# A change to a kernel

A Trainium2 kernel in raw Bass. Each change is traced through the code before it is run; then its result is given, and at the end why.

## The inputs

From the reference program:

~~~python
kernel_name = 'mk_gnn_resnorm_d4_gnn_r16_58fa3b'
~~~

The reference program's inputs, by name, type and shape:

~~~text
x: float32 [6250, 128]
src: int32 [100000]
dst: int32 [100000]
edge_weight: float32 [100000]
L0_gnn_W1: float32 [128, 128]
L0_gnn_b1: float32 [128]
L0_gnn_W2: float32 [128, 128]
L0_gnn_b2: float32 [128]
L0_gnn_W3: float32 [128, 128]
L0_gnn_b3: float32 [128]
L1_gnn_Wl: float32 [128, 128]
L1_gnn_bl: float32 [128]
L1_gnn_Wr: float32 [128, 128]
L1_gnn_br: float32 [128]
L1_gnn_We: float32 [1, 128]
L1_gnn_att: float32 [4, 32]
L1_gnn_bias: float32 [128]
L2_gnn_Wl1: float32 [128, 256]
L2_gnn_bl1: float32 [256]
L2_gnn_Wr1: float32 [128, 256]
L2_gnn_Wl2: float32 [256, 128]
L2_gnn_bl2: float32 [128]
L2_gnn_Wr2: float32 [256, 128]
L3_gnn_W1: float32 [128, 128]
L3_gnn_b1: float32 [128]
L3_gnn_W2: float32 [128, 128]
L3_gnn_b2: float32 [128]
~~~

## The kernel

This version passes the check below. Parts that the changes do not touch are left out, as marked.

~~~python
from contextlib import ExitStack
import concourse.bass as bass
from concourse import mybir
ALU = mybir.AluOpType
ACT = mybir.ActivationFunctionType
AX = mybir.AxisListType
F32 = mybir.dt.float32
I32 = mybir.dt.int32
U32 = mybir.dt.uint32
I16 = mybir.dt.int16
H16 = mybir.dt.float16
BF = mybir.dt.bfloat16
R32 = mybir.dt.float32r
P = 128
U = 8
RING = 4
EPS = 1e-5
FAR = 1 << 20
BIG = 1e30
FIRST = (13, 13, 12, 8, 4)
SWEEPS = (13, 13, 12, 12)
BACKS = (13, 12, 12, 12)
SPLIT = 6
MOST = 7
HALVES = 5
QUEUE = 5
TURN = 4
PIECE = 56
RECORD = PIECE + PIECE // 2
THEN = 10
WIDTH = 1024
def build(nc, x, src, dst, edge_weight, W1, b1, W2, b2, W3, b3, gWl, gbl, gWr, gbr, gWe, gatt, gbias,
          sWl1, sbl1, sWr1, sWl2, sbl2, sWr2, mW1, mb1, mW2, mb2, out):
    N, D = x.shape
    E = src.shape[0]
    H, HC = gatt.shape
    TILES = -(-N // P)
    CT = TILES + 1
    NC = CT * P
    CHUNKS = -(-E // P)
    VISITS = -(-(CHUNKS + TILES - 1) // (U * RING)) * U * RING
    GROUPS = VISITS // U
    ROUNDS = GROUPS // RING
    VT = -(-VISITS // P)
    COLS = -(-E // (P * 16)) * 16
    EPAD = COLS * P
    CH2 = EPAD // P
    NPAD = TILES * P
    NODES_LAST = N - (TILES - 1) * P
    TW = TILES * P
    VP = VT * P
    STEPS = COLS // U
    PIECES = COLS // PIECE
    HALF = COLS // 2
    DUMP = P * COLS
    ROWQ = NC // 256
    assert D == P and CH2 == COLS and CH2 >= CHUNKS and N + P - 1 <= NC and COLS <= WIDTH and STEPS % 2 == 0
    assert ROWQ * 256 == NC and DUMP % 256 == 0 and NPAD < 8191 and NC <= 8192 and COLS <= 2048
    assert sum(FIRST) == CT and sum(SWEEPS) == CT and sum(BACKS) == TILES and COLS % PIECE == 0
    ctx = ExitStack()
    with ctx:
        def sb(name, shape, dt=F32):
            return ctx.enter_context(nc.sbuf_tensor(name, shape, dt))
        def pb(name, shape, dt=F32):
            return ctx.enter_context(nc.psum_tensor(name, shape, dt))
        def sem(name):
            return ctx.enter_context(nc.semaphore(name))
        def dram(name, shape, dt=F32):
            return nc.dram_tensor(name, shape, dt, kind="Internal").ap()
        tab = [dram(f"tab{k}", (NPAD, D)) for k in range(3)]
        edge_key = dram("edge_key", (CH2, P), I32)
        edge_oth = dram("edge_oth", (CH2, P), I32)
        edge_w = dram("edge_w", (CH2, P))
        ends_sum = dram("ends_sum", (NPAD, D))
        gathered = dram("gathered", (VISITS // U * P, U * D))
        cells = dram("cells", (DUMP + NPAD * NC, 1), H16)
        cells_b = dram("cells_b", (DUMP + CT * P * NC, 1), H16)
        listed = [dram(f"listed{k}", (P * PIECES, RECORD), I32) for k in range(2)]
        adj_b = cells_b[DUMP:DUMP + CT * P * NC, :].rearrange("(n c) o -> n (c o)", c=NC)
        adj = cells[DUMP:DUMP + NPAD * NC, :].rearrange("(n c) o -> n (c o)", c=NC)
        ident = sb("ident", [P, P])
        ones = sb("ones", [P, P])
        zeros = sb("zeros", [P, P])
        epsb = sb("epsb", [P, 1])
        pcol = sb("pcol", [P, 2])
        iota_f = sb("iota_f", [P, P])
        vcol_i = sb("vcol_i", [P, VT], I32)
        vcol = sb("vcol", [P, VT])
        X = sb("X", [P, TILES, D])
        Z = sb("Z", [P, TILES, D])
        V = sb("V", [P, CT, D])
        EXT = H + H + 1
        GW = D + EXT
        ACROSS = U + 1
        EXT0 = -(-(TILES + ACROSS - 1) * GW // 64) * 64
        QB = 2 * 7 * P
        HALFAT = CT * 2 * P
        WIDEN = QUEUE * MOST * P
        BIGW = max(EXT0 + VISITS * EXT, 2 * TW, HALFAT + HALVES * SWEEPS[0] * P // 2)
        big_at = -(-nc.sbuf_base // 32) * 32
        big = sb("big", [P, BIGW])
        WORKW = max(WIDEN + 2 * QB, 4 * U * P + RING * U * GW)
        work_at = -(-nc.sbuf_base // 32) * 32
        work = sb("work", [P, WORKW])
        rows2 = nc.alloc_sbuf_tensor_at("rows2", [P, CT, 2 * D], R32, offset=big_at)
        wides = nc.alloc_sbuf_tensor_at("wides", [P, QUEUE, MOST * P], R32, offset=work_at)
        identr = sb("identr", [P, P], R32)
        queue_i = sb("queue_i", [P, 2, RECORD], I32)
        idxA = sb("idxA", [P, VP], I32)
        relA = sb("relA", [P, VP])
        wA = sb("wA", [P, VP])
        tile_rows = sb("tile_rows", [64, VP], I32)
        tiles_row, slots_row = tile_rows[0:1, :], tile_rows[32:33, :]
        tvT = sb("tvT", [VT, P], I32)
        lst = sb("lst", [P, 40])
        stage = sb("stage", [P, RING * U], I32)
        W = sb("W", [P, 15, D])
        bcol = sb("bcol", [P, 2])
        brow = sb("brow", [P, 11, D])
        degin = sb("degin", [P, TILES])
        dinv = sb("dinv", [P, TILES])
        degout = sb("degout", [P, TILES])
        dinv2 = sb("dinv2", [P, TILES])
        hasin = sb("hasin", [P, TILES])
        stat = sb("stat", [P, 3, TILES])
        nn = sb("nn", [P, 2, CT])
        nodei = sb("nodei", [P, CT], I32)
        cnt16 = sb("cnt16", [P, CT], H16)
        unit16 = sb("unit16", [P, 2], H16)
        ready_i = sb("ready_i", [1, 4 + PIECES], I32)
        banks = pb("banks", [P, 8, 512])
        ps = banks[:, 0:4, :].rearrange("p (h b) (u f) -> p h (b u) f", h=2, f=P)
        pm = banks[:, 4:8, :].rearrange("p (h b) n -> p h (b n)", h=2)
        s_const = sem("s_const")
        s_chain = sem("s_chain")
        s_go = sem("s_go")
        s_pe = sem("s_pe")
        s_ev = [sem("s_ev0"), sem("s_ev1")]
        s_edges = sem("s_edges")
        s_tail = sem("s_tail")
        s_list = sem("s_list")
        s_first = sem("s_first")
        s_rows = sem("s_rows")
        s_tv = sem("s_tv")
        s_xin = sem("s_xin")
        s_w = sem("s_w")
        s_coh = sem("s_coh")
        s_cmm = sem("s_cmm")
        s_cols = sem("s_cols")
        s_root = sem("s_root")
        s_sort = sem("s_sort")
        s_none = sem("s_none")
        s_zero = [sem(f"s_zero{w}") for w in range(len(FIRST))]
        s_zeroed = sem("s_zeroed")
        s_scat = [[sem(f"s_scat{k}_{j}") for j in range(2)] for k in range(2)]
        s_written = sem("s_written")
        s_half = [sem(f"s_half{j}") for j in range(HALVES)]
        s_widea = sem("s_widea")
        s_wided = sem("s_wided")
        s_used = sem("s_used")
        s_flata = sem("s_flata")
        s_flatd = sem("s_flatd")
        s_over = sem("s_over")
        s_sumsa = sem("s_sumsa")
        s_sumsd = sem("s_sumsd")
        s_q = sem("s_q")
        s_src = sem("s_src")
        s_hi = sem("s_hi")
        s_hp = sem("s_hp")
        s_zero_b = sem("s_zero_b")
        s_kept = [sem(f"s_kept{k}") for k in range(2)]
        s_queue = [[sem(f"s_queue{k}_{j}") for j in range(2)] for k in range(2)]
        s_xcol = [sem(f"s_xcol{j}") for j in range(8)]
        s_up = sem("s_up")
        s_tab = sem("s_tab")
        s_cols_in = [sem(f"s_cols_in{n}") for n in range(7)]
        s_mean = sem("s_mean")
        s_square = sem("s_square")
        s_staged = sem("s_staged")
        s_pass = sem("s_pass")
        s_gath = [sem(f"s_gath{j}") for j in range(RING)]
        s_store = [sem(f"s_store{j}") for j in range(RING)]
        s_back = [sem(f"s_back{j}") for j in range(RING)]
        s_xlback = sem("s_xlback")
        s_oh = sem("s_oh")
        s_mm = sem("s_mm")
        s_add = sem("s_add")
        s_oT = sem("s_oT")
        s_oTc = sem("s_oTc")
        s_p1 = sem("s_p1")
        s_exp = sem("s_exp")
        s_msgs = sem("s_msgs")
        s_sum = sem("s_sum")
        s_clear = sem("s_clear")
        s_out = sem("s_out")
        s_blank = sem("s_blank")
        s_both = sem("s_both")
        s_kept_sum = sem("s_kept_sum")
        block = ctx.enter_context(nc.Block())
        Zf, Vf = [t[:, :, :].rearrange("p t f -> p (t f)") for t in (Z, V)]
        Zi, Vi, bigi = Zf.bitcast(I32), Vf.bitcast(I32), big[:, :].bitcast(I32)
        half = lambda a, n: a.bitcast(H16)[:, 0:n]
        chi, clo = [half(big[:, k * HALF:(k + 1) * HALF], COLS) for k in range(2)]
        at = 6 * HALF
        iota8 = big[:, at:at + P * U // 2].bitcast(H16).rearrange("p (n u) -> p n u", u=U)
        at += P * U // 2
        chunk_no = big[:, at:at + COLS]
        at += COLS
        assert at <= TW
        dst_far, src_any, src_far = [bigi[:, TW + k * COLS:TW + (k + 1) * COLS] for k in range(3)]
        w_row = big[:, TW + 3 * COLS:TW + 4 * COLS]
        records = [bigi[:, TW + 4 * COLS + k * PIECES * RECORD:TW + 4 * COLS + (k + 1) * PIECES * RECORD] for k in range(2)]
        cell_i, cell_b = [a.rearrange("p (b n) -> p b n", n=RECORD)[:, :, 0:PIECE] for a in records]
        assert TW + 4 * COLS + 2 * PIECES * RECORD <= HALFAT
        dump_i = bigi[:, HALFAT:HALFAT + COLS]
        pieces = lambda a: a.rearrange("p (b n) -> p b n", n=PIECE)
        none16 = work[:, 2048:2048 + NC // 2].bitcast(H16)
        tz = [Zf[:, k * COLS:(k + 1) * COLS] for k in range(8)]
        tzi = [Zi[:, k * COLS:(k + 1) * COLS] for k in range(8)]
        iota_i = Zi[:, 7 * COLS:7 * COLS + P]
        keys = [Vf[:, k * WIDTH:(k + 1) * WIDTH] for k in range(2)]
        same, onesw, alike, rowf = [Vf[:, 2 * WIDTH + 800 * k:2 * WIDTH + 800 * k + COLS + 1] for k in range(4)]
        firsts_i, upto, firsts_s = tzi[5][0:1, :], tz[6], tzi[6][0:1, :]
        rows = Vf[:, 0:3 * VP].rearrange("p (a g e) -> p g a e", a=3, g=VT)
        rowsi = Vi[:, 0:3 * VP].rearrange("p (a g e) -> p g a e", a=3, g=VT)
        relR = Vf[:, 3 * VP:4 * VP].rearrange("p (g e) -> p g e", g=VT)
# ... lines 227 to 239 left out
        OC = V
# ... lines 241 to 244 left out
        Y = big[:, TW:2 * TW].rearrange("p (t f) -> p t f", f=D)
# ... lines 246 to 275 left out
        def pmv(h, n=7):
            return pm[:, h, 0:n * P].rearrange("p (t f) -> p t f", f=P)
        BT = 7
        NB = TILES // BT
        assert NB * BT == TILES
        HC_N = -(-TW // 512)
        chunk_of_batch = lambda n: -(-(n + 1) * BT * P // 512) - 1
        HIDDEN = []
        for c in range(HC_N + 1):
            if c < HC_N:
                HIDDEN += [f"hidden {c} {a}" for a in range(2)]
            HIDDEN += [f"p {n}" for n in range(NB) if chunk_of_batch(n) == c - 1]
        def staggered(first, second):
            names = []
            for n in range(NB + 1):
                names += [f"{first} {n}"] * (n < NB) + [f"{second} {n - 1}"] * (n > 0)
            return names
        ORDER = ["ready", "broadcast A", "tvA", "relA", "idxA", "weights", "lanes", "degrees", "turn mW"]
# ... lines 294 to 303 left out
        BATCH = {name: n for n, name in enumerate(ORDER)}
        GO = ["sources", "cells", "marks", "cuts", "firsts A", "cvA", "tvT A", "rows A", "lanes", "counted columns", "degrees",
              "carry sources", "carries", "carried", "largest", "shifted", "self shifted", "nodes"]
        def go(name):
            return GO.index(name) + 1
        UP = ["x1", "x_l", "x2", "x3", "h3", "x4"]
        TABLES = ["x_l", "x3", "h3"]
        def up(name, n=NB - 1):
            return UP.index(name) * NB + n + 1
        def stored(name):
            return (TABLES.index(name) + 1) * NB * 16
        PASSES = 5
        SPLITS = [NB] * PASSES + [NB + 1] * 2
        def split_no(k, n):
            return sum(SPLITS[:k]) + n
        def split_tiles(n):
            return slice(n * BT, min((n + 1) * BT, CT))
        BACK = range(PASSES, PASSES + 2)
        def sweeps_of(k):
            return BACKS if k in BACK else FIRST if k == 0 else SWEEPS
        def depth(k):
            return CT if k in BACK else TILES
        def first_tile(k, w):
            return sum(sweeps_of(k)[:w])
        OTHER = PASSES - 1
        def of_scalar(k, w):
            tiles = sweeps_of(k)[w]
            return (min(SPLIT, tiles // 2), tiles) if k == OTHER else (0, min(SPLIT, tiles // 2))
        def of_vector(k, w):
            tiles = sweeps_of(k)[w]
            return (0, min(SPLIT, tiles // 2)) if k == OTHER else (min(SPLIT, tiles // 2), tiles)
        def bank_tiles(k, w):
            tiles = sweeps_of(k)[w]
            spans = []
            for a, z in (of_scalar(k, w), of_vector(k, w)):
                middle = z if z - a <= 4 else a + (z - a + 1) // 2
                spans += [(a, middle), (middle, z)]
            return spans
        def used_banks(k, w, first):
            spans = bank_tiles(k, w)
            return [(j, 1 if spans[first + 1][0] < spans[first + 1][1] else 2) for j in (first, first + 1) if spans[j][0] < spans[j][1]]
        def turned_tiles(k, w, j):
            a, z = bank_tiles(k, w)[j]
            return range(first_tile(k, w) + a, first_tile(k, w) + z)
        def sweep_no(k, w):
            return sum(len(sweeps_of(i)) for i in range(k)) + w
        def strip_no(k, w, s):
            return sum(len(sweeps_of(i)) * depth(i) for i in range(k)) + w * depth(k) + s
        def registers(engine, row, first, n, most):
            return nc.values_load_multi_w_load_instructions(
                row[0:1, bass.ds(first, n)], engines=[engine], min_val=0, max_val=most,
                skip_runtime_bounds_check_because="the row was made from sums that the shapes bound")[1]
        def bounded(engine, row, first, n, most):
            return nc.values_load_multi_w_load_instructions(row[0:1, bass.ds(first, n)], engines=[engine], min_val=0, max_val=most)[1]
        EDGES = 16 * 8
        CONSTS = 16
        SETTLED = 16 * COLS // 2
        ADD0 = 4 * U
        FULL = E // COLS
        EVEN = FULL // 16 * 16
        def tail_row(engine, to, of, s):
            engine.dma_start(to[FULL:FULL + 1, 0:E - FULL * COLS],
                             of[FULL * COLS:E].rearrange("(p c) -> p c", p=1)).then_inc(s, 16)
        @block.sync
        def _(sp):
            sp.wait_ge(s_const, 3)
            for to, of in ((dst_far, dst), (src_far, src), (w_row, edge_weight)):
                for a, z in ((0, EVEN), (EVEN, FULL)):
                    sp.dma_start(to[a:z, :], of[a * COLS:z * COLS].rearrange("(p c) -> p c", c=COLS)).then_inc(s_edges, 16)
            sp.wait_ge(s_edges, EDGES)
            sp.wait_ge(s_tail, 16)
            sp.wait_ge(s_go, go("sources"))
            for to, of in ((edge_key, dst_far), (edge_oth, src_any), (edge_w, w_row)):
                sp.dma_start(to.rearrange("c e -> (c e)").rearrange("(p c) -> p c", c=COLS), of).then_inc(s_list, 16)
            sp.wait_ge(s_list, 48)
            with nc.allow_non_contiguous_dma(reason="the first key of each chunk"):
                sp.dma_start(firsts_i[:, 0:CH2], edge_key[:, 0:1].rearrange("c a -> a c")).then_inc(s_first, 16)
            sp.dma_start(X[:, 0:TILES - 1, :], x[0:(TILES - 1) * P, :].rearrange("(t p) f -> p t f", p=P)).then_inc(s_xin, 16)
            sp.dma_start(X[0:NODES_LAST, TILES - 1, :], x[(TILES - 1) * P:N, :]).then_inc(s_xin, 16)
            for k, w in enumerate((W1, W2, W3, gWl, gWr)):
                sp.dma_start(W[:, k, :], w).then_inc(s_w, 16)
            for k, w in ((5, sWl1), (7, sWr1)):
                sp.dma_start(W[:, k:k + 2, :], w.rearrange("f (a b) -> f a b", a=2)).then_inc(s_w, 16)
            for k, w in ((9, sWl2), (11, sWr2)):
                sp.dma_start(W[:, k:k + 2, :], w.rearrange("(a f) b -> f a b", a=2)).then_inc(s_w, 16)
            for k, w in ((13, mW1), (14, mW2)):
                sp.dma_start(W[:, k, :], w).then_inc(s_w, 16)
            for k, b in enumerate((b1, b2, b3, sbl2, mb1, mb2, gbl, gbr, gbias, gWe.rearrange("a b -> (a b)"), gatt.rearrange("a b -> (a b)"))):
                sp.dma_start(brow[:, k, :], b.rearrange("(a f) -> a f", a=1).to_broadcast([P, D])).then_inc(s_w, 16)
            with nc.allow_non_contiguous_dma(reason="256 numbers, one to a partition"):
                sp.dma_start(bcol[:, :], sbl1.rearrange("(a f) -> f a", a=2)).then_inc(s_w, 16)
            sp.wait_ge(s_go, go("cells"))
            sp.dma_start(listed[1].rearrange("(p b) n -> p (b n)", p=P), records[1]).then_inc(s_kept[1], 16)
            sp.wait_ge(s_go, go("tvT A"))
            for g in range(VT):
                for row in (tiles_row, slots_row):
                    sp.dma_start(row[:, g * P:(g + 1) * P], tvT[g:g + 1, :]).then_inc(s_tv, 16)
            sp.wait_ge(s_go, go("cuts"))
            written = bounded(mybir.EngineType.SP, ready_i, 0, len(FIRST) - 1, PIECES)
            def dense_strips(k, first=0, last=None):
                every = [(w, s) for w in range(len(sweeps_of(k))) for s in range(depth(k))]
                for w, s in every[first:last]:
                    if k == 0 and s == 0:
                        if w < len(FIRST) - 1:
                            sp.wait_ge(s_written, written[w])
                        else:
                            for j in range(2):
                                sp.wait_ge(s_scat[0][j], SETTLED)
                    m, tiles, c = strip_no(k, w, s), sweeps_of(k)[w], first_tile(k, w) * P
                    if m >= HALVES:
                        sp.wait_ge(s_widea, m - HALVES + 1)
                        sp.wait_ge(s_wided, m - HALVES + 1)
                    matrix = adj_b if k in BACK else adj
                    sp.dma_start(halves[:, m % HALVES, 0:tiles * P], matrix[s * P:(s + 1) * P, c:c + tiles * P]).then_inc(s_half[m % HALVES], 16)
            def rows_out(name, buf):
                k = TABLES.index(name)
                for n in range(NB):
                    sp.wait_ge(s_up, up(name, n))
                    sp.dma_start(tab[k][n * BT * P:(n + 1) * BT * P, :].rearrange("(t p) f -> p t f", p=P),
                                 buf[:, n * BT:(n + 1) * BT, :]).then_inc(s_tab if k == 0 else s_cols_in[n], 16)
            for k in range(3):
                dense_strips(k)
            rows_out("x_l", Z)
            sp.wait_ge(s_both, 1)
            sp.dma_start(ends_sum.rearrange("(t p) f -> p t f", p=P), sumT).then_inc(s_kept_sum, 16)
            with sp.Fori(0, ROUNDS) as i:
                for j in range(RING):
                    sp.wait_ge(s_gath[j], i * (16 * U) + 16 * U)
                    sp.dma_start(gathered[bass.ds(i * (RING * P) + j * P, P), :].rearrange("p (u f) -> p u f", u=U), msg[:, j, :, :]).then_inc(s_store[j], 16)
            sp.wait_ge(s_go, go("shifted"))
            def read_back(a, z):
                with sp.Fori(a, z) as i:
                    for j in range(RING):
                        sp.wait_ge(s_mm, i * RING + (GROUPS + j + 1))
                        sp.dma_start(msg[:, j, :, :], gathered[bass.ds(i * (RING * P) + j * P, P), :].rearrange("p (u f) -> p u f", u=U)).then_inc(s_back[j], 16)
            read_back(0, ROUNDS // 2)
            sp.wait_ge(s_kept_sum, 16)
            sp.dma_start(Z[:, :, :], tab[0].rearrange("(t p) f -> p t f", p=P)).then_inc(s_xlback, 16)
            sp.dma_start(V[:, 0:TILES, :], ends_sum.rearrange("(t p) f -> p t f", p=P)).then_inc(s_xlback, 16)
            read_back(ROUNDS // 2, ROUNDS)
            sp.wait_ge(s_go, go("nodes"))
            dense_strips(3)
            sp.wait_ge(s_pe, BATCH[f"q {NB - 1}"] + 1)
            dense_strips(4)
            for j in range(2):
                sp.wait_ge(s_scat[1][j], SETTLED)
            for r, (name, buf) in enumerate((("x3", X), ("h3", Z))):
                dense_strips(PASSES + r, 0, HALVES)
                rows_out(name, buf)
                dense_strips(PASSES + r, HALVES)
            for n in range(NB):
                sp.wait_ge(s_up, up("x4", n))
                full = BT if n < NB - 1 else BT - 1
                sp.dma_start(out[n * BT * P:(n * BT + full) * P, :].rearrange("(t p) f -> p t f", p=P), X[:, n * BT:n * BT + full, :]).then_inc(s_out, 16)
            sp.dma_start(out[(TILES - 1) * P:N, :], X[0:NODES_LAST, TILES - 1, :]).then_inc(s_out, 16)
            sp.wait_ge(s_out, 16 * (NB + 1))
        @block.gpsimd
        def _(pool):
            pool.memset(dst_far, FAR).then_inc(s_const, 1)
            pool.memset(src_far, FAR).then_inc(s_const, 1)
            pool.memset(w_row, 0.0).then_inc(s_const, 1)
            pool.wait_ge(s_const, 3)
            tail_row(pool, src_far, src, s_tail)
            pool.memset(X[:, TILES - 1, :], 0.0).then_inc(s_const, 1)
            pool.memset(ident[:, :], 0.0).then_inc(s_const, 1)
            pool.memset(ones[:, :], 1.0).then_inc(s_const, 1)
            pool.memset(zeros[:, :], 0.0).then_inc(s_const, 1)
            pool.memset(epsb[:, :], EPS).then_inc(s_const, 1)
            pool.iota(iota_i, pattern=[[1, P]], base=0, channel_multiplier=0).then_inc(s_const, 1)
            pool.iota(chunk_no, pattern=[[1, COLS]], base=0, channel_multiplier=0, allow_small_or_imprecise_dtypes=True).then_inc(s_const, 1)
            pool.iota(vcol_i[:, :], pattern=[[P, VT]], base=0, channel_multiplier=1).then_inc(s_const, 1)
            pool.iota(pcol[:, :], pattern=[[1, 2]], base=0, channel_multiplier=1, allow_small_or_imprecise_dtypes=True).then_inc(s_const, 1)
            pool.iota(dump_i, pattern=[[1, COLS]], base=0, channel_multiplier=COLS).then_inc(s_const, 1)
            pool.memset(onesw, 1.0).then_inc(s_const, 1)
            pool.wait_ge(s_const, 14)
            pool.affine_select(out=ident[:, :], in_=ident[:, :], compare_op=ALU.not_equal, fill=1.0, base=0,
                               pattern=[[-1, P]], channel_multiplier=1).then_inc(s_const, 1)
            pool.wait_ge(s_const, 15)
            pool.tensor_copy(identr[:, :], ident[:, :]).then_inc(s_const, 1)
            def fetch(k, b):
                pool.dma_start(queue_i[:, b % 2, :], listed[k][b * P:(b + 1) * P, :]).then_inc(s_queue[k][b % 2], 16)
            def scatter(k, to, first, last):
                for b in range(first, last):
                    pool.wait_ge(s_queue[k][b % 2], 16 * (b // 2 + 1))
                    if k == 0:
                        pool.wait_ge(s_zeroed, zeroed[b])
                        pool.sem_inc(s_pass, 1)
                    for u in range(PIECE):
                        if u == 8:
                            if b:
                                pool.wait_ge(s_scat[k][(b - 1) % 2], 16 * PIECE * ((b - 1) // 2 + 1))
                                if k == 0:
                                    pool.sem_inc(s_written, 1)
                            if b + 1 < PIECES:
                                fetch(k, b + 1)
                        pool.indirect_dma_start(to[:, :], bass.IndirectOffsetOnAxis(ap=queue_i[:, b % 2, u:u + 1].bitcast(U32), axis=0),
                                                queue_i[:, b % 2, PIECE:RECORD].bitcast(H16)[:, u:u + 1], None).then_inc(s_scat[k][b % 2], 16)
            pool.wait_ge(s_go, go("cells"))
            pool.dma_start(listed[0].rearrange("(p b) n -> p (b n)", p=P), records[0]).then_inc(s_kept[0], 16)
            pool.wait_ge(s_kept[0], 16)
            fetch(0, 0)
            pool.wait_ge(s_go, go("cuts"))
            zeroed = bounded(mybir.EngineType.Pool, ready_i, len(FIRST) - 1, PIECES, len(FIRST))
            scatter(0, cells, 0, 1)
            pool.wait_ge(s_go, go("cvA"))
            for g in range(VT):
                for a, of in enumerate((edge_key, edge_oth, edge_w)):
                    to = rows if a == 2 else rowsi
                    pool.indirect_dma_start(to[:, g, a, :], None, of[:, :],
                                            bass.IndirectOffsetOnAxis(ap=cvi[:, g:g + 1].bitcast(U32), axis=0)).then_inc(s_rows, 16)
            scatter(0, cells, 1, PIECES)
            for j in range(2):
                pool.wait_ge(s_scat[0][j], SETTLED)
            pool.sem_inc(s_written, 1)
            pool.wait_ge(s_zero_b, 16 * CT)
            pool.wait_ge(s_kept[1], 16)
            fetch(1, 0)
            scatter(1, cells_b, 0, THEN)
            with pool.Fori(0, ROUNDS) as i:
                for j in range(RING):
                    pool.wait_ge(s_staged, i * RING + (j + 1))
                    pool.sem_inc(s_pass, 1)
                    for u in range(U):
                        pool.indirect_dma_start(msg[:, j, u, :], None, tab[0][:, :],
                                                bass.IndirectOffsetOnAxis(ap=stage[:, j * U + u:j * U + u + 1].bitcast(U32), axis=0)).then_inc(s_gath[j], 16)
            pool.wait_ge(s_go, go("carried"))
            pool.wait_ge(s_kept_sum, 16)
            pool.memset(accP, 0.0).then_inc(s_blank, 1)
            pool.wait_ge(s_exp, 1)
            with pool.Fori(0, ROUNDS) as i:
                for j in range(RING):
                    of_group = bass.ds(i * (RING * U) + j * U, U)
                    m = msg[:, j, :, :].rearrange("p u (h c) -> p u h c", h=H)
                    by_head = ext[:, of_group, 0:H].rearrange("p u (h o) -> p u h o", o=1).to_broadcast([P, U, H, HC])
                    pool.wait_ge(s_back[j], i * 16 + 16)
                    pool.tensor_copy(rows_of[:, j, :, D:GW], ext[:, of_group, :]).then_inc(s_msgs, 1)
                    pool.tensor_tensor(m, m, by_head, ALU.mult).then_inc(s_msgs, 1)
            scatter(1, cells_b, THEN, PIECES)
            def column_rows(r):
                if r == 0:
                    pool.wait_ge(s_pe, BATCH[f"unmap 4 {NB - 1}"] + 1)
                for t in range(CT):
                    n = t // BT
                    if t % BT == 0 and n < NB:
                        pool.wait_ge(s_cols_in[n], 16 * (r + 1))
                        if r == 1:
                            pool.wait_ge(s_pe, BATCH[f"mean 0 {n}"] + 1)
                    pool.indirect_dma_start(V[:, t, :], None, tab[1 + r][0:min(n + 1, NB) * BT * P, :],
                                            bass.IndirectOffsetOnAxis(ap=nodei[:, t:t + 1].bitcast(U32), axis=0)).then_inc(s_xcol[t // BT], 16)
            for r in range(2):
                column_rows(r)
        @block.scalar
        def _(act):
            def root(milestone, of):
                act.wait_ge(s_go, go(milestone))
                act.activation(of, of, ACT.Sqrt).then_inc(s_root, 1)
            def roots(m):
                for n in range(NB):
                    act.wait_ge(s_mean, m * NB + n + 1)
                    for t in range(n * BT, (n + 1) * BT):
                        last = act.activation(X[:, t, :], Z[:, t, :], ACT.Square, bias=stat[:, 0, t:t + 1], accum_out=stat[:, 1, t:t + 1])
                    last.then_inc(s_square, 1)
                    act.wait_ge(s_square, m * NB + n + 1)
                    part = stat[:, 1, n * BT:(n + 1) * BT]
                    act.activation(part, part, ACT.Sqrt, bias=epsb[:, :], scale=1.0 / D).then_inc(s_root, 1)
            def evacuate(name, to, n=7):
                b = BATCH[name]
                act.wait_ge(s_pe, b + 1)
                act.copy(to, pmv(b % 2, n)).then_inc(s_ev[b % 2], 1)
            def high(n, of, relu=False):
                tiles = split_tiles(n)
                act.activation(rows2[:, tiles, 0:D], of[:, tiles, :], ACT.Relu if relu else ACT.Copy).then_inc(s_hi, 1)
            def high_back(k, n):
                tiles = split_tiles(n)
                act.wait_ge(s_xcol[n], 16 * (tiles.stop - tiles.start) * (k - PASSES + 1))
                high(n, V)
            def widen(k, w, s):
                m = strip_no(k, w, s)
                act.wait_ge(s_half[m % HALVES], 16 * (m // HALVES + 1))
                if 2 * m >= QUEUE:
                    act.wait_ge(s_used, 2 * m - QUEUE + 1)
                a, z = of_scalar(k, w)
                to, of = wides[:, 2 * m % QUEUE, 0:(z - a) * P], halves[:, m % HALVES, a * P:z * P]
                if k in (OTHER - 1, OTHER):
                    act.activation(to, of, ACT.Copy, accum_out=degs[:, s, k - OTHER + 1, w:w + 1]).then_inc(s_widea, 1)
                else:
                    act.copy(to, of).then_inc(s_widea, 1)
            def flatten(k, w):
                act.wait_ge(s_used, 2 * strip_no(k, w, depth(k) - 1) + 1)
                for j, n in used_banks(k, w, 0):
                    a, z = bank_tiles(k, w)[j]
                    act.copy(Vf[:, (first_tile(k, w) + a) * P:(first_tile(k, w) + z) * P], banks[:, 4 * (w % 2) + j, 0:(z - a) * P]).then_inc(s_flata, n)
            def settle(k, w):
                for j, n in used_banks(k, w, 0):
                    tiles = turned_tiles(k, w, j)
                    act.wait_ge(s_over, 4 * sweep_no(k, w) + j + 1)
                    act.copy(Vf[:, tiles.start * P:tiles.stop * P], banks[:, 4 * (w % 2) + j, 0:len(tiles) * P]).then_inc(s_sumsa, n)
            def dense(k, begun, following):
                for w in range(len(sweeps_of(k))):
                    for s in range(depth(k)):
                        if k in BACK and w == 0 and s % BT == 0:
                            high_back(k, s // BT)
                        if not (begun and w == 0 and s == 0):
                            widen(k, w, s)
                        if w and s == 1:
                            flatten(k, w - 1)
                        if w and s == TURN + 2 and k not in BACK:
                            settle(k, w - 1)
                if following:
                    widen(k + 1, 0, 0)
                flatten(k, len(sweeps_of(k)) - 1)
                if k not in BACK:
                    settle(k, len(sweeps_of(k)) - 1)
            batch_of = lambda buf, n: buf[:, n * BT:(n + 1) * BT, :]
            act.wait_ge(s_const, 3)
            tail_row(act, dst_far, dst, s_edges)
            tail_row(act, w_row, edge_weight, s_edges)
            act.wait_ge(s_first, 16)
            act.wait_ge(s_none, 1)
            def clear_section(w):
                c, n = sum(FIRST[:w]) * P, FIRST[w] * P
                for t in range(TILES):
                    act.dma_start(adj[t * P:(t + 1) * P, c:c + n], none16[:, 0:n]).then_inc(s_zero[w], 16)
            clear_section(0)
            clear_section(1)
            for w in range(len(FIRST)):
                act.wait_ge(s_zero[w], 16 * TILES)
                act.sem_inc(s_zeroed, 1)
                if w + 2 < len(FIRST):
                    clear_section(w + 2)
                elif w + 2 == len(FIRST):
                    for t in range(CT):
                        act.dma_start(adj_b[t * P:(t + 1) * P, :], none16).then_inc(s_zero_b, 16)
            root("degrees", dinv[:, :])
            for n in range(NB):
                act.wait_ge(s_src, n + 1)
                high(n, Z)
            act.wait_ge(s_zero_b, 16 * CT)
            for k in range(3):
                dense(k, k > 0, k < 2)
                evacuate(f"unmap {k} 0", batch_of(V, 0))
                evacuate(f"unmap {k} 1", batch_of(V, 1))
                for n in range(NB):
                    if k < 2:
                        act.wait_ge(s_src, split_no(k + 1, n) + 1)
                        high(n, Z, True)
                    if n + 2 < NB:
                        evacuate(f"unmap {k} {n + 2}", batch_of(V, n + 2))
            roots(0)
            for n in range(NB):
                evacuate(f"turn X1 {n}", batch_of(Y, n))
            act.wait_ge(s_tab, stored("x_l"))
            with act.Fori(0, ROUNDS) as i:
                for j in range(RING):
                    act.wait_ge(s_add, i * (RING * U) + (U * (j - RING + 1) + ADD0))
                    act.copy(stage[:, j * U:(j + 1) * U], idxA[:, bass.ds(i * (RING * U) + j * U, U)]).then_inc(s_staged, 1)
                    act.wait_ge(s_oT, i * RING + (j + 1))
                    act.copy(diag[:, j % 2, :, :], pm[:, j % 2, :].rearrange("p (u f) -> p u f", f=P)).then_inc(s_oTc, 1)
            act.wait_ge(s_go, go("shifted"))
            act.activation(ext[:, :, 0:H], ext[:, :, 0:H], ACT.Exp).then_inc(s_exp, 1)
            with act.Fori(0, ROUNDS) as i:
                for j in range(RING):
                    act.wait_ge(s_sum, i * RING + (j + 1))
                    act.copy(gslots[j % 2], zeros[:, 0:1].rearrange("p (a b) -> p a b", b=1).to_broadcast([P, 3, 3 * GW])).then_inc(s_clear, 1)
            act.wait_ge(s_go, go("self shifted"))
            act.activation(c12, c12, ACT.Exp).then_inc(s_exp, 1)
            roots(1)
            for n in range(NB):
                act.wait_ge(s_up, up("x2", n))
                high(n, X)
            for n in range(NB):
                evacuate(f"turn X {n}", batch_of(Z, n))
            dense(3, False, False)
            for n in range(NB):
                evacuate(f"turn agg {n}", batch_of(V, n))
            act.wait_ge(s_w, 16 * 23)
            for c in range(HC_N):
                for a in range(2):
                    b = BATCH[f"hidden {c} {a}"]
                    w = min(512, TW - c * 512)
                    act.wait_ge(s_pe, b + 1)
                    act.activation(hidden[a][:, c * 512:c * 512 + w], pm[:, b % 2, 0:w], ACT.Relu,
                                   bias=bcol[:, a:a + 1]).then_inc(s_ev[b % 2], 1)
            act.wait_ge(s_pe, BATCH[f"q {NB - 1}"] + 1)
            act.wait_ge(s_src, split_no(3, NB))
            for n in range(NB):
                high(n, V)
            dense(4, False, False)
            roots(2)
            for r in range(2):
                dense(PASSES + r, False, False)
            roots(3)
        @block.tensor
        def _(pe):
            pe.sem_inc(s_mm, RING)
            pe.sem_inc(s_cmm, 2)
            pe.wait_ge(s_const, CONSTS)
            def room(b):
                if b >= 2:
                    pe.wait_ge(s_ev[b % 2], (b - 2) // 2 + 1)
            def quiet(name):
                for h in range(2):
                    pe.wait_ge(s_ev[h], (BATCH[name] + 1 - h) // 2)
            def turn(name, sources):
                b = BATCH[name]
                room(b)
                for i, m in enumerate(sources):
                    last = pe.transpose(pm[0:m.shape[1], b % 2, i * P:i * P + m.shape[0]], m, ident[0:m.shape[0], 0:m.shape[0]])
                last.then_inc(s_pe, 1)
            def turns(name, of, ready=None):
                for n in range(NB):
                    if ready:
                        pe.wait_ge(s_up, up(ready, n))
                    turn(f"{name} {n}", [of(t) for t in range(n * BT, (n + 1) * BT)])
            def products(b, pairs):
                room(b)
                for i, ab in enumerate(pairs):
                    for n, (lhsT, rhs) in enumerate(ab):
                        last = pe.matmul(pm[:, b % 2, i * P:(i + 1) * P], lhsT, rhs, start=(n == 0), stop=(n == len(ab) - 1))
                last.then_inc(s_pe, 1)
            def product(name, n, pairs_of):
                products(BATCH[name], [pairs_of(t) for t in range(n * BT, (n + 1) * BT)])
# ... lines 726 to 736 left out
            pe.matmul(col_ps, zeros[:, :], zeros[:, 0:CT], start=True, stop=False, skip_group_check=True)
            with pe.Fori(0, STEPS // 2) as i:
                for h in range(2):
                    pe.wait_ge(s_coh, i * 2 + (h + 1))
                    for u in range(U):
                        last = pe.matmul(col_ps, ohl[:, h, :, u], ohh[:, h, :, u], start=False, stop=False, skip_group_check=True)
                    last.then_inc(s_cmm, 1)
            pe.matmul(col_ps, zeros[:, :], zeros[:, 0:CT], start=False, stop=True, skip_group_check=True).then_inc(s_cols, 1)
            pe.wait_ge(s_go, go("rows A"))
# ... lines 746 to 763 left out
            def turn_over(k, w):
                pe.wait_ge(s_flata, 2 * (sweep_no(k, w) + 1))
                pe.wait_ge(s_flatd, 2 * (sweep_no(k, w) + 1))
                for j, n in used_banks(k, w, 0) + used_banks(k, w, 2):
                    for i, t in enumerate(turned_tiles(k, w, j)):
                        last = pe.transpose(banks[:, 4 * (w % 2) + j, i * P:(i + 1) * P], OC[:, t, :], ident[:, :])
                    last.then_inc(s_over, n)
            def dense(k, first):
                back = k in BACK
                for w in range(len(sweeps_of(k))):
                    for s in range(depth(k)):
# ... lines 775 to 777 left out
                        for side in range(2):
# ... lines 779 to 782 left out
                            if s == 0 and side == 0 and w == 1:
                                quiet(first)
                            if s == 0 and side == 0 and w >= 2:
                                pe.wait_ge(s_flata if back else s_sumsa, 2 * (sweep_no(k, w - 2) + 1))
# ... lines 787 to 806 left out
            def unmap(name, n, pairs_of):
                pe.wait_ge(s_q, uses[0] + 1)
                q = qbuf[uses[0] % 2]
                uses[0] += 1
                products(BATCH[name], [pairs_of(n * BT + i, q[:, 0, i, :], q[:, 1, i, :]) for i in range(BT)])
            def evacuated(name):
                b = BATCH[name]
                pe.wait_ge(s_ev[b % 2], b // 2 + 1)
# ... lines 815 to 900 left out
        def _(dve):
            n_chain = [0]
            n_go = [0]
            def link(ins):
                n_chain[0] += 1
                ins.then_inc(s_chain, 1)
                dve.wait_ge(s_chain, n_chain[0])
            def reached(name):
                n_go[0] += 1
                assert go(name) == n_go[0], name
                dve.sem_inc(s_go, 1)
            n_up = [0]
            def arose(name, n):
                n_up[0] += 1
                assert up(name, n) == n_up[0], name
                dve.sem_inc(s_up, 1)
            def wide(a, n=D):
                return a.rearrange("p (t o) -> p t o", o=1).to_broadcast([P, a.shape[1], n])
            def over(a, n=TILES):
                return a.rearrange("p (o f) -> p o f", o=1).to_broadcast([P, n, a.shape[1]])
            def evac(name, of):
                b = BATCH[name]
                dve.wait_ge(s_pe, b + 1)
                of(pmv(b % 2))
                dve.sem_inc(s_ev[b % 2], 1)
            def evacs(name, of):
                for n in range(NB):
                    evac(f"{name} {n}", lambda s: of(n, s))
# ... lines 929 to 956 left out
            def exchange(of, to, k, mirrored):
                a, b = [t.rearrange("p (n h k) -> p n h k", h=2, k=k) for t in (of, to)]
                turn = slice(None, None, -1) if mirrored else slice(None)
                dve.tensor_tensor(b[:, :, 0, :], a[:, :, 0, :], a[:, :, 1, turn], ALU.min).then_inc(s_sort, 1)
                dve.tensor_tensor(b[:, :, 1, turn], a[:, :, 0, :], a[:, :, 1, turn], ALU.max).then_inc(s_sort, 1)
# ... lines 962 to 973 left out
            for a in records:
                counts = a.bitcast(H16).rearrange("p (b n) -> p b n", n=2 * RECORD)[:, :, 2 * PIECE:2 * RECORD]
                link(dve.tensor_copy(counts, pieces(alike[:, 0:COLS])))
            link(dve.tensor_scalar(part_i, in_order, 8191, None, ALU.bitwise_and))
# ... lines 978 to 1011 left out
            def ready(s):
                sums = s.rearrange("p t f -> p (t f)")[0:1, 0:many]
                link(dve.tensor_scalar(ahead[0:1, 0:PIECES], iota_f[0:1, 0:PIECES], float(P * PIECE), None, ALU.mult))
                link(dve.tensor_tensor(begun, ahead[0:1, 0:PIECES].rearrange("p (o b) -> p o b", o=1).to_broadcast([1, many, PIECES]),
                                       sums.rearrange("p (w o) -> p w o", o=1).to_broadcast([1, many, PIECES]), ALU.is_lt))
                link(dve.tensor_reduce(cut_no[0:1, 0:many], begun, AX.X, ALU.add))
                needed = cut_b[0:1, 0:many * PIECES].rearrange("p (b w) -> p b w", w=many)
                link(dve.tensor_scalar(ahead_b[0:1, 0:PIECES], ahead[0:1, 0:PIECES], float(P * PIECE), None, ALU.add))
                link(dve.tensor_tensor(needed, sums.rearrange("p (o w) -> p o w", o=1).to_broadcast([1, PIECES, many]),
                                       ahead_b[0:1, 0:PIECES].rearrange("p (b o) -> p b o", o=1).to_broadcast([1, PIECES, many]), ALU.is_lt))
# ... lines 1022 to 1043 left out
            reached("tvT A")
            wide8 = lambda a, first, n: a[:, first].rearrange("p (o u) -> p o u", o=1).to_broadcast([P, n, U])
            with dve.Fori(0, STEPS // 2) as i:
                for h in range(2):
                    first = bass.ds(i * (2 * U) + h * U, U)
                    dve.wait_ge(s_cmm, i * 2 + (h + 1))
                    dve.tensor_tensor(ohh[:, h, :, :], iota8[:, 0:CT, :], wide8(chi, first, CT), ALU.is_equal)
                    dve.tensor_tensor(ohl[:, h, :, :], iota8, wide8(clo, first, P), ALU.is_equal).then_inc(s_coh, 1)
            dve.wait_ge(s_list, 48)
            dve.wait_ge(s_rows, 16 * VT * 3)
# ... lines 1054 to 1068 left out
            def lanes(s):
                lane = s.rearrange("p t f -> p (t f)")[:, 0:CT]
                link(dve.tensor_scalar(nn[:, 0, :], lane, -1.0, pcol[:, 0:1], ALU.mult, ALU.add))
# ... lines 1072 to 1094 left out
            def fill(n):
                link_q = dve.tensor_tensor(qbuf[n_q[0] % 2], iota_f[:, :].rearrange("p (a t n) -> p a t n", a=1, t=1).to_broadcast([P, 2, BT, P]),
                                           nn[:, :, n * BT:(n + 1) * BT].rearrange("p a (t o) -> p a t o", o=1).to_broadcast([P, 2, BT, P]), ALU.is_equal)
                link_q.then_inc(s_q, 1)
                n_q[0] += 1
            def second(k, n, of, floor=False):
                tiles = split_tiles(n)
                dve.wait_ge(s_hi, split_no(k, n) + 1)
                to, high = rows2[:, tiles, D:2 * D], rows2[:, tiles, 0:D]
                if floor:
                    last = dve.scalar_tensor_tensor(out=to, in0=of[:, tiles, :], scalar=0.0, in1=high, op0=ALU.max, op1=ALU.subtract)
                else:
                    last = dve.tensor_tensor(to, of[:, tiles, :], high, ALU.subtract)
                last.then_inc(s_hp, 1)
            def widen(k, w, s):
                m = strip_no(k, w, s)
                a, z = of_vector(k, w)
                dve.wait_ge(s_half[m % HALVES], 16 * (m // HALVES + 1))
                if 2 * m + 1 >= QUEUE:
                    dve.wait_ge(s_used, 2 * m + 1 - QUEUE + 1)
                dve.tensor_copy(wides[:, (2 * m + 1) % QUEUE, 0:(z - a) * P], halves[:, m % HALVES, a * P:z * P]).then_inc(s_wided, 1)
            def flatten(k, w):
                dve.wait_ge(s_used, 2 * strip_no(k, w, depth(k) - 1) + 2)
                for j, n in used_banks(k, w, 2):
                    a, z = bank_tiles(k, w)[j]
                    dve.tensor_copy(Vf[:, (first_tile(k, w) + a) * P:(first_tile(k, w) + z) * P], banks[:, 4 * (w % 2) + j, 0:(z - a) * P]).then_inc(s_flatd, n)
            def settle(k, w):
                for j, n in used_banks(k, w, 2):
                    tiles = turned_tiles(k, w, j)
                    dve.wait_ge(s_over, 4 * sweep_no(k, w) + j + 1)
                    dve.tensor_copy(Vf[:, tiles.start * P:tiles.stop * P], banks[:, 4 * (w % 2) + j, 0:len(tiles) * P]).then_inc(s_sumsd, n)
# ... lines 1126 to 1145 left out
            def scale_add(out, sums, scale, add, n):
                for i in range(BT):
                    t = n * BT + i
                    last = dve.scalar_tensor_tensor(out=out[:, t, :], in0=sums[:, i, :], scalar=scale[:, t:t + 1], in1=add(t), op0=ALU.mult, op1=ALU.add)
                link(last)
# ... lines 1151 to 1188 left out
                def begin_sums(n):
                    dve.wait_ge(s_hp, split_no(k, n) + 1)
                    if k < 2:
                        link(dve.tensor_tensor(batch_of(Z, n), over(brow[:, k, :], BT), wide(dinv[:, n * BT:(n + 1) * BT]), ALU.mult))
                    else:
                        link(dve.tensor_tensor(batch_of(Z, n), over(brow[:, k, :], BT), batch_of(X, n), ALU.add))
                dense(k, k > 0, k < 2, begin_sums)
                def gcn(n):
                    if n + 2 < NB:
                        dve.wait_ge(s_pe, BATCH[f"unmap {k} {n}"] + 1)
                        fill(n + 2)
                    evac(f"gcn {k} {n}", lambda s: scale_add(Z, s, dinv2 if k < 2 else dinv, lambda t: Z[:, t, :], n))
# ... lines 1201 to 1208 left out
            def x_l(n, s):
                link(dve.tensor_tensor(batch_of(Z, n), s, over(brow[:, 6, :], BT), ALU.add))
                arose("x_l", n)
# ... lines 1212 to 1214 left out
            We, att = brow[:, 9, :], brow[:, 10, :]
            def onehot(rel, first, j, at):
                dve.wait_ge(s_mm, at)
                dve.tensor_tensor(oh[:, j % 2, :, :], over(iota_f[:, 0:P], U),
                                  rel[:, first].rearrange("p (u o) -> p u o", o=1).to_broadcast([P, U, P]),
                                  ALU.is_equal).then_inc(s_oh, 1)
            dve.wait_ge(s_tab, stored("x_l"))
# ... lines 1222 to 1244 left out
            def masks(s):
                link(dve.tensor_scalar(tmpR, s, 0.0, None, ALU.is_ge))
                link(dve.scalar_tensor_tensor(out=tmpR, in0=s, scalar=P - 0.5, in1=tmpR, op0=ALU.is_le, op1=ALU.mult))
                link(dve.scalar_tensor_tensor(out=keyR, in0=s, scalar=1.0, in1=tmpR, op0=ALU.add, op1=ALU.mult))
                link(dve.tensor_scalar(keyR, keyR, -1.0, None, ALU.add))
                link(dve.tensor_scalar(tmpR, tmpR, -1.0, BIG, ALU.add, ALU.mult))
# ... lines 1251 to 1259 left out
            VL = VISITS - (VT - 1) * P
            def scores_rows(h):
                def of(s):
                    link(dve.tensor_tensor(A5[:, h, 0:VT - 1, :], s[:, 0:VT - 1, :], tmpR[:, 0:VT - 1, :], ALU.add))
                    link(dve.tensor_tensor(A5[0:VL, h, VT - 1, :], s[0:VL, VT - 1, :], tmpR[0:VL, VT - 1, :], ALU.add))
                return of
# ... lines 1266 to 1314 left out
                def shift(s):
                    m = s.rearrange("p g e -> p (g e)")[:, 0:VISITS]
                    link(dve.tensor_tensor(ext[:, :, H + c], m, lastT[:, 0:VISITS], ALU.mult))
                    if c < H:
                        link(dve.tensor_tensor(ext[:, :, c], ext[:, :, c], m, ALU.subtract))
# ... lines 1320 to 1325 left out
            dve.wait_ge(s_oh, GROUPS + 1)
            def matrices(first, j):
                dve.tensor_tensor(oh[:, j % 2, :, :], over(iota_ps, U),
                                  relA[:, first].rearrange("p (u o) -> p u o", o=1).to_broadcast([P, U, P]), ALU.is_equal).then_inc(s_oh, 1)
            for j in range(2):
                dve.wait_ge(s_mm, GROUPS + RING)
                matrices(slice(j * U, (j + 1) * U), j)
            def sum_round(i, last):
                g8 = i * (RING * U)
                for j in range(RING):
                    (t,) = registers(mybir.EngineType.DVE, tiles_row, g8 + j * U, 1, TILES - 1)
                    dve.wait_ge(s_mm, i * RING + (GROUPS + j + 1 + RING))
                    dve.wait_ge(s_sum, i * RING + (j + 2))
                    part = accP[:, bass.ds(t * GW, ACROSS * GW)].rearrange("p (b n) -> p b n", b=3)
                    dve.tensor_tensor(part, part, gslots[j % 2], ALU.add).then_inc(s_sum, 1)
                    if not (last and j >= RING - 2):
                        matrices(bass.ds(g8 + (j + 2) * U, U), j)
# ... lines 1343 to 1391 left out
            def sage(n):
                evac(f"unmap 4 {n}", lambda s: scale_add(Z, s, degin, lambda t: Z[:, t, :], n))
                if n + 2 < NB:
                    fill(n + 2)
# ... lines 1396 to 1406 left out
            def mean(r, n):
                evac(f"mean {r} {n}", lambda s: scale_add(Z, s, degout, lambda t: brow[:, 4 + r, :], n))
                z = batch_of(Z, n)
                if r == 0:
                    link(dve.tensor_scalar(z, z, 0.0, None, ALU.max))
                else:
                    link(dve.scalar_tensor_tensor(out=z, in0=z, scalar=0.0, in1=batch_of(X, n), op0=ALU.max, op1=ALU.add))
# ... lines 1414 to 1421 left out
_INS = ["x", "src", "dst", "edge_weight", "L0_gnn_W1", "L0_gnn_b1", "L0_gnn_W2", "L0_gnn_b2", "L0_gnn_W3", "L0_gnn_b3",
# ... lines 1423 to 1425 left out
def kernel(**inputs):
# ... lines 1427 to 1432 left out
    for name in _INS:
        a = _np.ascontiguousarray(inputs[name])
        arrays[f"in_{name}_dram"] = a
        args.append(nc.dram_tensor(f"in_{name}_dram", a.shape, _mybir.dt.from_np(a.dtype), kind="ExternalInput").ap())
    shape = inputs["x"].shape
    args.append(nc.dram_tensor("out_0_dram", shape, _mybir.dt.float32, kind="ExternalOutput").ap())
# ... lines 1439 to 1442 left out
~~~

## The check

Each version is built for the chip and then run in the instruction-level simulator with its race detector on. The run must end, and the outputs must be finite and agree with the reference within bounds. A version can fail by a data race, a semaphore race, a deadlock, NaN or inf, wrong values, a read of memory that it has not written, or a refusal by the build. The simulator fills memory that was never written with NaN and refuses most reads of bytes that still belong to an earlier tile.

## Change 1, to the kernel above

~~~diff
--- before.py
+++ after.py
@@ -28,6 +28,7 @@
 PIECE = 56
 RECORD = PIECE + PIECE // 2
 THEN = 10
+AHEAD = 4
 WIDTH = 1024
 def build(nc, x, src, dst, edge_weight, W1, b1, W2, b2, W3, b3, gWl, gbl, gWr, gbr, gWe, gatt, gbias,
           sWl1, sbl1, sWr1, sWl2, sbl2, sWr2, mW1, mb1, mW2, mb2, out):
@@ -496,6 +497,9 @@
                                     pool.sem_inc(s_written, 1)
                             if b + 1 < PIECES:
                                 fetch(k, b + 1)
+                        before = b * PIECE + u - AHEAD
+                        if before >= first * PIECE:
+                            pool.wait_ge(s_scat[k][before // PIECE % 2], 16 * (before // PIECE // 2 * PIECE + before % PIECE + 1))
                         pool.indirect_dma_start(to[:, :], bass.IndirectOffsetOnAxis(ap=queue_i[:, b % 2, u:u + 1].bitcast(U32), axis=0),
                                                 queue_i[:, b % 2, PIECE:RECORD].bitcast(H16)[:, u:u + 1], None).then_inc(s_scat[k][b % 2], 16)
             pool.wait_ge(s_go, go("cells"))
~~~

### Trace

1. Hunk one adds the module constant `AHEAD = 4`. Hunk two, inside `scatter(k, to, first, last)` on the gpsimd queue, adds before each `pool.indirect_dma_start` a wait on `s_scat[k][before // PIECE % 2]`, with `before = b * PIECE + u - AHEAD`. Touched: semaphores `s_scat[0..1][0..1]`. No buffer, shape or offset changes.

2. Are the name and arithmetic legal? `AHEAD` is at module level and used nowhere else in the print; `THEN` is unaffected. `b` and `u` are Python integers, so each wait has a constant value. No operand or SBUF space is added.

3. Can the index reach an increment that has not been issued? For k=0, `scatter(0, cells, 0, 1)`, b=0:
   - u=0..3 give before=-4..-1, below 0, so no wait.
   - u=4 gives before=0, semaphore `s_scat[0][0]`, value 16*(0+0+1)=16.
   - u=55 gives before=51, value 16*52=832.
   The DMAs issued by then are 0..54, total 880. Every value is reachable.

4. The second call is `scatter(0, cells, 1, PIECES)`. At b=1, u=0..3, before=52..55 is below 56, so there is no wait. At u=4, before=56, parity 1, value 16. At b=2, u=0, before=108, 108//56=1, parity 1, value 16*(0+52+1)=848. At b=2, u=3 the value is 896, which is all of piece 1. At b=2, u=4, before=112, parity 0, value 16*(56+0+1)=912, and piece 0 had given 896. The arithmetic agrees with the existing wait at u == 8, `16 * PIECE * ((b - 1) // 2 + 1)`.

5. Last trip, b=PIECES-1, u=55: before is the fifth from last of that parity, and four DMAs of its piece precede the one about to be issued. The value is below `SETTLED`. For k=1 the calls start at 0 and at `THEN`=10, and b=10, u=0..3 is skipped by `before >= first * PIECE`. Does any wait form a cycle? Each waits only for scatters already issued on the same queue, whose own prerequisites (`s_queue`, `s_zeroed`) were met first. No deadlock.

6. Which increments can satisfy the new wait? Take k=0, b=0, u=4. Scatters 0, 1, 2 and 3 have all been issued with `.then_inc(s_scat[k][b % 2], 16)` on `s_scat[0][0]`, and nothing has waited on any of them. The wait asks for 16 of a possible 64. Scatter 1's sixteen, or a mixture of partial increments from 0 to 3, meets it just as well as scatter 0's.

7. Could the queue's order rescue that? All four are SWDGE DMAs on one queue. The Trainium skill's page on DMA says sixteen engines finish independently, that two in-flight DMAs sharing one semaphore let an intermediate wait pass on the later one's counts, and that nothing orders DMAs across engines. Issue order therefore does not close the question.

8. Middle trip, b=2, u=20: before=128, parity 0, value 16*(56+16+1)=1168. In flight on that semaphore may be scatters 16..19 of the piece. The maximum is 16*(56+20)=1216, so 48 surplus counts are possible and the wait is again ambiguous. Only u=3 of a following piece waits for everything issued on its semaphore.

9. Do the old waits have this form? At u == 8 the previous piece's semaphore is awaited at 16*56 per piece, and the current piece increments the other parity. `SETTLED` is the full total. `s_gath[j]` at `i * (16 * U) + 16 * U` covers every gather issued to it. `s_zero[w]` at `16 * TILES` and `s_rows` at `16 * VT * 3` are complete totals too. These are unambiguous; the added partial waits are not.

10. Does any data hazard arise from the early pass? `queue_i` reuse by `fetch(k, b + 1)` still follows the full-piece wait at u == 8 or the `SETTLED` totals, and `s_written` follows one of them also. No memory access depends on the partial wait, so values and data ordering stay as before. The left-out lines (dense, kernel, ready) do not alter this queue.

11. Weighing: bounds, reachability, memory order and values hold. The remaining fault is certain in structure and met first at b=0, u=4 on `s_scat[0][0]`, value 16 with four DMAs outstanding. The race detector is expected to report a wait that different increments can meet. The residual doubt is whether it treats increments of one gpsimd queue as ordered. Forecast: a semaphore race.

Verdict before the run: it fails with a semaphore race (chance of passing: 21 in 100).

### Result

The version failed with a semaphore race.

~~~text
SemaphoreRace: Pool (I-4814) waits for semaphore $126 s_scat0_0 >= 16, which can be met by Pool (I-4802) (incremented it to 16) and also by Pool (I-4811) (incremented it to 64): on hardware the wait may pass after either.
~~~

## Trying a fix

Step 6 found this fault: I-4802 and I-4811 are likely scatters 0 and 3, whose increments end at 16 and 64, and I-4814 is the wait at u=4. The repair must wait for every count already issued on that semaphore; draining once per `AHEAD` scatters does so without new semaphores.

~~~diff
--- before.py
+++ after.py
@@ -498,6 +498,6 @@
                             if b + 1 < PIECES:
                                 fetch(k, b + 1)
-                        before = b * PIECE + u - AHEAD
-                        if before >= first * PIECE:
+                        before = b * PIECE + u - 1
+                        if u % AHEAD == 0 and before >= first * PIECE:
                             pool.wait_ge(s_scat[k][before // PIECE % 2], 16 * (before // PIECE // 2 * PIECE + before % PIECE + 1))
                         pool.indirect_dma_start(to[:, :], bass.IndirectOffsetOnAxis(ap=queue_i[:, b % 2, u:u + 1].bitcast(U32), axis=0),
~~~

At u=4 the wait now asks for 64, all that scatters 0 to 3 give; at u=8 it asks for 128. At u=0 of a later piece it asks for the previous parity's full total. No surplus increment is outstanding at any of these waits, and each count has been issued, so no deadlock follows. The window becomes groups of four within a call. `SETTLED` and the old u == 8 waits keep their totals. A fault hidden elsewhere is the remaining risk. Chance of passing: 90 in 100.

The patched version passed the check.

The run confirms that full-total waits remove the race; the patched version was not run on a chip. The patch cures the fault but gives up the rolling overlap. The groups of four bound one call's own scatters, not what is in flight across two calls. Where a call starts at b=1 or `THEN`, its u=0 drain is skipped, so at b=1 up to eight can be in flight; `before >= 0` would mend that. "must wait for every count" is too strict: uncounted increments ordered after the counted ones are safe.

## Why change 1 failed

By the Trainium skill's DMA page, sixteen engines finish independently, so an intermediate count on a shared semaphore does not say which DMA has landed. Before the change, `s_scat` was awaited only at the full-piece wait at `u == 8` and at the `SETTLED` totals.

On a chip the wait could pass early. No memory access relies on it, though: reuse of `queue_i` and `s_written` are held by the `u == 8` wait and the `SETTLED` totals, which are also in the passing kernel. By the code, only the intended throttle would be loose, so the checker alone objects (not run on a chip).

The trace in hindsight. The forecast was right, and by the true cause. Steps 6 and 7 decided it, and the patched version bears them out: with full totals the check passes.

Step 5 has a false count: "four DMAs of its piece precede the one about to be issued". At u=55, 55 DMAs of the piece precede it (0 to 54). Four of them, 51 to 54, are not covered by an earlier throttle wait.

The result settles step 11's doubt: the increments of these scatters, though all from one Pool queue, are not taken as ordered. Step 10's finding, that no data depends on the wait, holds by the code.

To carry over. When a change throttles DMAs by waiting for the nth of several on one shared semaphore, count what has been issued on it by then; the wait is sound if every increment that it does not count is ordered after the wait or after the counted ones. The full total issued so far meets this where every later increment is ordered after the wait, as on the one queue here.
